# A change to a kernel

A Trainium2 kernel in raw Bass. Each change is traced through the code before it is run; then its result is given, and at the end why.

## The inputs

The reference program's inputs, by name, type and shape:

~~~text
x: float32 [32, 32, 512]
ctx_1024: float32 [32, 257, 512]
mask_Bx1xS2_if1: int32 [32, 1, 257]
L0_xattn_Wq: float32 [512, 512]
L0_xattn_bq: float32 [512]
L0_xattn_Wk: float32 [512, 512]
L0_xattn_bk: float32 [512]
L0_xattn_Wv: float32 [512, 512]
L0_xattn_bv: float32 [512]
L0_xattn_Wo: float32 [512, 512]
L0_xattn_bo: float32 [512]
L0_attn_qkv_weights: float32 [512, 1536]
L0_ffn_q_w: float32 [512, 512]
L0_ffn_q_b: float32 [512]
L0_ffn_k_w: float32 [512, 256]
L0_ffn_k_b: float32 [256]
L0_ffn_v_w: float32 [512, 256]
L0_ffn_v_b: float32 [256]
L0_ffn_o_w: float32 [512, 512]
L0_ffn_o_b: float32 [512]
L0_ffn_router_w: float32 [512, 8]
L0_ffn_router_b: float32 [8]
L0_ffn_w1: float32 [8, 512, 1024]
L0_ffn_b1: float32 [8, 1024]
L0_ffn_w2: float32 [8, 1024, 512]
L0_ffn_b2: float32 [8, 512]
L1_attn_Wq: float32 [2, 128, 512]
L1_attn_Wk: float32 [128, 512]
L1_attn_Wv: float32 [128, 512]
L1_attn_Wo: float32 [512, 256]
L1_ffn_router_w: float32 [8, 512]
L1_ffn_w1: float32 [8, 512, 2048]
L1_ffn_w2: float32 [8, 2048, 512]
~~~

## The kernel

This version passes the check below. Parts that the changes do not touch are left out, as marked.

~~~python
from contextlib import ExitStack
import numpy as np
import concourse.bass as bass
from concourse import mybir
F32 = mybir.dt.float32
F32R = mybir.dt.float32r
I32 = mybir.dt.int32
U32 = mybir.dt.uint32
ALU = mybir.AluOpType
ACT = mybir.ActivationFunctionType
X = mybir.AxisListType.X
ds = bass.ds
P = 128
B, S, D = 32, 32, 512
# ... lines 15 to 18 left out
NB = P // S
SL = 4
H, DH = 16, 32
G = 4
LAT, KPH = 256, 16
E = 8
ST = 2 * B * S // P + E - 1
F0, F1 = 1024, 2048
HS = 128
# ... lines 28 to 32 left out
for _name, _n in (("ident", P), ("ones", P), ("before", P), ("eye_tile", T * 32),
                  ("causal", S), ("cos", HS), ("sin", HS), ("block_causal", P),
# ... lines 35 to 39 left out
def tables():
# ... lines 41 to 47 left out
    theta = np.float32(10000.0) ** (np.float32(-2.0) * np.arange(0, HS, 2, dtype=np.float32) / np.float32(HS))
# ... lines 49 to 75 left out
class Core:
    def __init__(self, nc, ctx, A):
        self.nc, self.A = nc, A
        self.sb = lambda name, shape, dt=F32: ctx.enter_context(nc.sbuf_tensor(name, shape, dt))
        self.x = self.sb("x", [P, T, D])
        self.rows = self.sb("rows", [P, T, D])
# ... lines 82 to 88 left out
        dram = lambda name, rows: nc.dram_tensor(name, [rows, D], F32, kind="Internal").ap()
        self.rows_out = dram("rows_out", (T + 1) * P)
        self.sums = [dram(f"sums{n}", (T + 1) * P) for n in range(2)]
        self.v_last = nc.dram_tensor("v_last", [B, D], F32, kind="Internal").ap()
# ... lines 93 to 95 left out
def phase_cross0(nc, core):
# ... lines 97 to 100 left out
    with ExitStack() as ctx:
        sb = lambda name, shape, dt=F32: ctx.enter_context(nc.sbuf_tensor("c0_" + name, shape, dt))
        sem = semaphores(nc, ctx, "c0_")
        pb = lambda name, banks: ctx.enter_context(nc.psum_tensor("c0_" + name, [P, banks, 512], F32))
        wq, wo = sb("wq", [P, K, D]), sb("wo", [P, K, D])
        wk, wv = core.rows[:, 0:K, :], core.rows[:, K:2 * K, :]
        wkh, wkl, wvh, wvl = (sb(n, [P, K, D], F32R) for n in ("wkh", "wkl", "wvh", "wvl"))
        zero = sb("zero", [P, D])
        bq, bk = sb("bq", [P, G]), sb("bk", [P, G])
        bv, bo = sb("bv", [P, D]), sb("bo", [P, D])
# ... lines 111 to 118 left out
        xn = sb("xn", [P, D])
# ... lines 120 to 122 left out
        v = sb("v", [P, 2, 2, D])
        vlast = sb("vlast", [B, D])
# ... lines 125 to 129 left out
        o = sb("o", [P, D])
        oT = sb("oT", [P, K, P])
        KV = pb("KV", 3)
        SC = pb("SC", 2)
# ... lines 134 to 170 left out
        def _(sp):
# ... lines 172 to 204 left out
            for spare in (core.rows_out, *core.sums):
# ... lines 206 to 256 left out
        def _(dve):
# ... lines 258 to 296 left out
            dve.tensor_tensor(klast[:].rearrange("p b g -> p g b"), SC[:, 0, 0:G * B].rearrange("p (g b) -> p g b", g=G),
# ... lines 298 to 307 left out
            def tile(j, first=False, last=False):
# ... lines 309 to 313 left out
                for b in range(NB):
                    i, s = NB * j + b, b % 2
                    more = not (last and b == NB - 1)
                    for hf in range(2):
                        heads = slice(2 * hf, 2 * hf + 2)
                        dve.drain()
                        dve.wait_ge(scores_ready, 2 * i + hf + 1)
                        dve.scalar_tensor_tensor(sm[:, s, heads, :], SC[:, :, 0:SK], float(DH) ** -0.5,
# ... lines 322 to 324 left out
                        dve.tensor_reduce(nmax[:, s, heads], sm[:, s, heads, :], X, ALU.max, negate=True)\
# ... lines 326 to 360 left out
        def _(act):
# ... lines 362 to 365 left out
            def copy_t(out, u, bank):
                act.wait_ge(t_ready, u)
                act.activation(out, TB[:, bank, 0:out.free_size()], ACT.Copy).then_inc(t_free[bank], 1)
            def high_ctx(r, loads, slot, e):
                act.wait_ge(ctx_in[r], 16 * loads)
                act.activation(ctxh[:, slot, :, e, :], raw[:, r], ACT.Copy).then_inc(ctx_high, 1)
            act.wait_ge(wk_in, 16)
            act.activation(wkh[:], wk, ACT.Copy).then_inc(w_high, 1)
# ... lines 374 to 376 left out
            act.activation(wvh[:], wv, ACT.Copy).then_inc(w_high, 1)
# ... lines 378 to 410 left out
        def _(pe):
            def free(bank, v):
# ... lines 413 to 418 left out
            def make_q(v):
                free(0, v)
# ... lines 421 to 435 left out
            def scores(i, b, hf):
                pe.wait_ge(masked, 2 * i + hf + 1)
                pe.sem_inc(scores_begun, 1)
                for g in range(G):
                    for r in range(2 * hf, 2 * hf + 2):
                        rows = slice(S * r, S * r + S)
                        op = pe.matmul(SC[S * g:S * g + S, r % 2, 0:SK], qT[rows, g, b, :], kT[rows, b // 2, b % 2, g, :],
# ... lines 443 to 458 left out
            for g in range(G):
                for k in range(K):
                    op = pe.matmul(SC[:, 0, B * g:B * g + B], wk[:, k, P * g:P * g + P], lastT[:, k, :],
# ... lines 462 to 467 left out
            def turn(j, n):
                free(n % 2, USES // 2 * j + n // 2)
# ... lines 470 to 475 left out
            def output(j, n):
                turn(j, n)
                free(0, USES // 2 * j + (n - 1) // 2 + 1)
# ... lines 479 to 486 left out
            def tile(j, first=False, last=False):
                for b in range(NB):
                    i, s = NB * j + b, b % 2
                    slot = (b // 2 + 1) % 2
                    keys, values = not (last and b >= 2), not (last and b == NB - 1)
# ... lines 492 to 516 left out
                    if values:
# ... lines 518 to 526 left out
                    if values:
# ... lines 528 to 547 left out
def phase_self0(nc, core):
    A, x, tab = core.A, core.x, core.tab
    with ExitStack() as ctx:
# ... lines 551 to 554 left out
        CHUNKS = ("Q", "K", "V", "LQK", "LV", "OUT")
        DEEP = {c: K for c in CHUNKS} | {"OUT": 2}
        WIDE = {c: D for c in CHUNKS} | {"LV": LAT}
        raw = {c: sb("raw" + c, [P, DEEP[c], WIDE[c]]) for c in CHUNKS}
        high = {c: sb("high" + c, [P, DEEP[c], WIDE[c]], F32R) for c in CHUNKS}
        low = {c: sb("low" + c, [P, DEEP[c], WIDE[c]], F32R) for c in CHUNKS}
        latb, latob = sb("latb", [P, LC]), sb("latob", [P, D])
# ... lines 562 to 564 left out
        xn = [sb(f"xn{n}", [P, D]) for n in range(2)]
        xh, xl = ([sb(f"{a}{n}", [P, K, P], F32R) for n in range(2)] for a in ("xh", "xl"))
        qT, kn, vn = sb("qT", [P, H, 32]), sb("kn", [P, D]), sb("vn", [P, D])
# ... lines 568 to 575 left out
        SC = [ctx.enter_context(nc.psum_tensor(f"s0_SC{n}", [P, 512], F32)) for n in range(2)]
        PV = ctx.enter_context(nc.psum_tensor("s0_PV", [P, 512], F32))
        PIECES = {c: K if c in "QKV" else 1 for c in CHUNKS}
        chunk_in = {c: [sem(f"in{c}{i}") for i in range(PIECES[c])] for c in CHUNKS}
        chunk_high, chunk_low = {c: sem("high" + c) for c in CHUNKS}, {c: sem("low" + c) for c in CHUNKS}
        biases_in, mhalf_set, rows_stored = sem("biases_in"), sem("mhalf_set"), sem("rows_stored")
        var_ready, rstd_ready, xn_ready, xh_ready = ([sem(f"{a}{n}") for n in range(2)] for a in ("var_ready", "rstd_ready", "xn_ready", "xh_ready"))
        made, free = ([sem(f"{a}{n}") for n in range(5)] for a in ("made", "free"))
# ... lines 584 to 590 left out
        BANK = {"Q": 0, "K": 1, "V": 2, "XT1": 3, "LQK": 4, "LV": 0, "AOT": 1, "XT0": 2, "OUT": 3, "LG": 1, "ROWST": 4}
        ORDER = (("Q", 0), ("K", 0), ("V", 0), ("XT1", 1), ("LQK", 1), ("AOT", 2), ("XT0", -1), ("LV", 1), ("OUT", 2), ("LG", 4), ("ROWST", 3))
        LAST_ORDERS = {T + 1: (("LG", 4), ("ROWST", 3), ("AOT", 2), ("LG", 3), ("OUT", 2)), T + 2: (("ROWST", 3), ("LG", 3))}
        PERIODS = range(-1, T + 1)
        place, counts = {}, [0] * 5
        for j in range(-1, T + 3):
            for name, lag in LAST_ORDERS.get(j, ORDER):
                if 0 <= j - lag < T:
                    counts[BANK[name]] += 1
                    place[name, j - lag] = (BANK[name], counts[BANK[name]])
        def bank(name, t):
            return R[:, place[name, t][0], :]
        def wait_made(eng, name, t):
            eng.wait_ge(made[place[name, t][0]], place[name, t][1])
        def wait_read(eng, name, t):
            eng.wait_ge(free[place[name, t][0]], place[name, t][1])
        def piece(a, c, i):
            return a[c][:, i:i + 1, :] if PIECES[c] > 1 else a[c][:]
        def is_tile(t):
            return 0 <= t < T
        block = ctx.enter_context(nc.Block())
        @block.sync
        def _(sp):
            for c in ("Q", "K", "V"):
                n = "QKV".index(c)
                for k in range(K):
                    sp.dma_start(raw[c][:, k, :], A["wqkv"][P * k:P * k + P, D * n:D * n + D]).then_inc(chunk_in[c][k], 16)
# ... lines 618 to 629 left out
        def _(pool):
# ... lines 631 to 636 left out
            def low_chunk(c):
                pool.wait_ge(chunk_high[c], 1)
                pool.tensor_tensor(piece(low, c, 0), piece(raw, c, 0), piece(high, c, 0).bitcast(F32), ALU.subtract).then_inc(chunk_low[c], 1)
# ... lines 640 to 650 left out
        def _(dve):
            by_head = lambda a: a.rearrange("p (h k) -> p h k", h=H)
            flat = lambda a: a.rearrange("p h k -> p (h k)")
# ... lines 654 to 667 left out
            def low_x(n, t):
                dve.wait_ge(xh_ready[n], t + 1)
                dve.tensor_tensor(xl[n][:].rearrange("p k n -> p (k n)"), bank(f"XT{n}", t),
                                  xh[n][:].rearrange("p k n -> p (k n)").bitcast(F32), ALU.subtract)\
                   .then_inc(free[place[f"XT{n}", t][0]], 1)
            def low_chunk(c, first=0, last=K):
                for i in range(first, last):
                    dve.wait_ge(chunk_high[c], i + 1)
                    dve.tensor_tensor(piece(low, c, i), piece(raw, c, i), piece(high, c, i).bitcast(F32), ALU.subtract)\
                       .then_inc(chunk_low[c], 1)
            def add_heads(t):
                dve.wait_ge(pv_made[0], t + 1)
                dve.drain()
                dve.tensor_tensor(hm[:], by_head(PV[:]), ri[0][:].unsqueeze(2).to_broadcast([P, H, DH]), ALU.mult).then_inc(heads_read, 1)
                dve.drain()
                dve.tensor_tensor(x[:, t, :], x[:, t, :], flat(hm[:]), ALU.add)
                variance(1, t)
            def query_T(t):
                wait_made(dve, "Q", t)
                dve.transpose(flat(qT[:]), bank("Q", t)).then_inc(free[place["Q", t][0]], 1)
            def latent_heads(t):
                dve.wait_ge(pv_made[1], t + 1)
                dve.drain()
                dve.tensor_tensor(ao[:].rearrange("p (h k) -> p h k", h=H), PV[:, 0:LAT].rearrange("p (h k) -> p h k", h=H),
                                  ri[1][:].unsqueeze(2).to_broadcast([P, H, KPH]), ALU.mult).then_inc(ao_ready, 1)
            def latent_query_key(t):
# ... lines 694 to 699 left out
                dve.tensor_tensor(lkn[:], bank("LQK", t)[:, LAT:2 * LAT], latb[:, LAT:2 * LAT], ALU.add)\
                   .then_inc(free[place["LQK", t][0]], 1)
                dve.drain()
                dve.transpose(flat(lqT[:]), flat(qpad[:]))
                dve.transpose(lkT[:], lkn[:]).then_inc(lqT_ready, 1)
            def latent_value(t):
                wait_made(dve, "LV", t)
                dve.tensor_tensor(lvn[:], bank("LV", t)[:, 0:LAT], latb[:, 2 * LAT:LC], ALU.add).then_inc(free[place["LV", t][0]], 1)
            def shift0(t):
                dve.wait_ge(sc_made[0], t + 1)
                dve.scalar_tensor_tensor(sm[0][:], by_head(SC[0][:]), float(DH) ** -0.5,
# ... lines 711 to 715 left out
            def shift1(t):
                dve.wait_ge(sc_made[1], t + 1)
                dve.tensor_reduce(nm[1][:], by_head(SC[1][:]), X, ALU.max, negate=True)
                dve.drain()
                dve.tensor_tensor(sm[1][:], by_head(SC[1][:]), nm[1][:].unsqueeze(2).to_broadcast([P, H, S]), ALU.add)\
                   .then_inc(shifted[1], 1)
            def exps(n, t):
                dve.wait_ge(exp_done[n], t + 1)
                dve.transpose(flat(pT[n][:]), flat(sm[n][:])).then_inc(pT_ready[n], 1)
# ... lines 725 to 727 left out
            def low_ao(t):
                dve.wait_ge(aoh_ready, t + 1)
                dve.tensor_tensor(aol[:].rearrange("p k n -> p (k n)"), bank("AOT", t)[:, 0:LAT],
                                  aoh[:].rearrange("p k n -> p (k n)").bitcast(F32), ALU.subtract).then_inc(free[place["AOT", t][0]], 1)
            def output(t):
                wait_made(dve, "OUT", t)
                dve.tensor_tensor(core.rows[:, t, :], bank("OUT", t), latob[:], ALU.add).then_inc(free[place["OUT", t][0]], 1)
            def logits(t):
                wait_made(dve, "LG", t)
                dve.tensor_tensor(lg[:, t, :], bank("LG", t)[:, 0:E], rb[:], ALU.add).then_inc(free[place["LG", t][0]], 1)
            for j in PERIODS:
# ... lines 739 to 777 left out
                if is_tile(j - 4):
                    logits(j - 4)
                if is_tile(j - 1):
                    exps(1, j - 1)
            logits(T - 3)
            latent_heads(T - 1)
            low_ao(T - 1)
            logits(T - 2)
            output(T - 1)
            logits(T - 1)
# ... lines 788 to 799 left out
        def _(act):
            def high_chunk(c, first=0, last=None):
                for i in range(first, last or PIECES[c]):
                    act.wait_ge(chunk_in[c][i], 16)
                    act.activation(piece(high, c, i), piece(raw, c, i), ACT.Copy).then_inc(chunk_high[c], 1)
            def copy(name, t, out):
                wait_made(act, name, t)
                act.activation(out, bank(name, t), ACT.Copy).then_inc(free[place[name, t][0]], 1)
            def high_x(n, t):
                wait_made(act, f"XT{n}", t)
                act.activation(xh[n][:].rearrange("p k n -> p (k n)"), bank(f"XT{n}", t), ACT.Copy).then_inc(xh_ready[n], 1)
            def high_ao(t):
                wait_made(act, "AOT", t)
                act.activation(aoh[:].rearrange("p k n -> p (k n)"), bank("AOT", t)[:, 0:LAT], ACT.Copy).then_inc(aoh_ready, 1)
# ... lines 814 to 816 left out
            def rows_T(t):
                wait_made(act, "ROWST", t)
                act.activation(rowsT[:].rearrange("p k n -> p (k n)"), bank("ROWST", t), ACT.Copy).then_inc(free[place["ROWST", t][0]], 1)
            for j in PERIODS:
                if is_tile(j):
                    if j == 0:
                        high_chunk("V")
                    copy("K", j, kn[:])
                    copy("V", j, vn[:])
# ... lines 826 to 843 left out
                if is_tile(j - 3):
                    rows_T(j - 3)
            rows_T(T - 2)
            high_ao(T - 1)
            rows_T(T - 1)
# ... lines 849 to 851 left out
        def _(pe):
            def open_bank(name, t):
                b, n = place[name, t]
                if n > 1:
                    pe.wait_ge(free[b], n - 1)
            def transposes(name, t, src, count):
# ... lines 858 to 860 left out
                op.then_inc(made[place[name, t][0]], 1)
            def project(name, t, i, x_high, x_low, low_ready):
# ... lines 863 to 869 left out
                if i < 2 * deep:
                    op = pe.matmul(out, x_high[:, i // 2, :], (low, high)[i % 2][name][:, i // 2, :], start=(i == 0), stop=False)
                else:
                    op = pe.matmul(out, x_low[:, i - 2 * deep, :], high[name][:, i - 2 * deep, :], start=False, stop=(i == 3 * deep - 1))
                if i == 3 * deep - 1:
                    op.then_inc(made[place[name, t][0]], 1)
            def self_project(name, t, i):
                if name == "Q" and i == 0:
                    pe.wait_ge(xh_ready[0], t + 1)
                project(name, t, i, xh[0], xl[0], lambda: wait_read(pe, "XT0", t))
            def latent_project(name, t, i):
                if name == "LQK" and i == 0:
                    pe.wait_ge(xh_ready[1], t + 1)
                project(name, t, i, xh[1], xl[1], lambda: wait_read(pe, "XT1", t))
# ... lines 884 to 887 left out
            def heads(out, w, h, lhs, rhs, done):
                for b in range(NB):
                    rows = slice(S * b, S * b + S)
                    op = pe.matmul(out[rows, w * h:w * h + w], lhs[rows, h, :], rhs(rows), start=(h == 0), stop=(h == H - 1),
                                   skip_group_check=True)
                if h == H - 1:
                    op.then_inc(done, 1)
            def scores(t, h):
# ... lines 896 to 900 left out
                heads(SC[0], 32, h, qT, lambda rows: kn[rows, 32 * h:32 * h + 32], sc_made[0])
            def sums(t, h):
                if h == 0:
                    wait_read(pe, "V", t)
                    pe.wait_ge(pT_ready[0], t + 1)
                    if t > 1:
                        pe.wait_ge(ao_ready, t - 1)
                heads(PV, 32, h, pT[0], lambda rows: vn[rows, 32 * h:32 * h + 32], pv_made[0])
            def latent_scores(t, h):
# ... lines 910 to 913 left out
                heads(SC[1], 32, h, lqT, lambda rows: lkT[rows, 32 * (h // 2):32 * (h // 2) + 32], sc_made[1])
            def latent_sums(t, h):
# ... lines 916 to 919 left out
                heads(PV, KPH, h, pT[1], lambda rows: lvn[rows, KPH * h:KPH * h + KPH], pv_made[1])
            def logits(t):
                open_bank("LG", t)
                wait_read(pe, "ROWST", t)
                for k in range(K):
                    op = pe.matmul(bank("LG", t)[:, 0:E], rowsT[:, k, :], rw[:, k, :], start=(k == 0), stop=(k == K - 1))
                op.then_inc(made[place["LG", t][0]], 1)
            def rows_T(t):
                wait_read(pe, "OUT", t)
                transposes("ROWST", t, core.rows[:, t, :], K)
# ... lines 930 to 932 left out
            def x_T(n, t):
                pe.wait_ge(xn_ready[n], t + 1)
                transposes(f"XT{n}", t, xn[n], K)
            for j in PERIODS:
# ... lines 937 to 939 left out
                if is_tile(j - 1):
                    for h in range(H):
                        sums(j - 1, h)
# ... lines 943 to 951 left out
                if is_tile(j - 1):
                    x_T(1, j - 1)
# ... lines 954 to 961 left out
                if is_tile(j + 1):
                    x_T(0, j + 1)
# ... lines 964 to 972 left out
                if is_tile(j - 4):
                    if j == 4:
                        pe.wait_ge(biases_in, BIASES)
                    logits(j - 4)
                if is_tile(j - 3):
                    rows_T(j - 3)
            logits(T - 3)
            rows_T(T - 2)
# ... lines 981 to 983 left out
            logits(T - 2)
            for i in range(6):
                out_project(T - 1, i)
            rows_T(T - 1)
            logits(T - 1)
def phase_mixture(nc, core, n, F, biased, eps, scale, inputs=None, out=None):
# ... lines 990 to 997 left out
    with ExitStack() as ctx:
# ... lines 999 to 1014 left out
        if biased:
            b1 = sb("b1", [P, E, NF])
            b2, b2r = sb("b2", [3 * 32, D]), sb("b2r", [3 * 32, D], F32R)
# ... lines 1018 to 1020 left out
        w2h, w2l = sb("w2h", [P, NF, D], F32R), sb("w2l", [P, NF, D], F32R)
# ... lines 1022 to 1027 left out
        values = hl if n else sb("values", [P, 2 * T, 3 * ST + 1], F32R)
        lane_hot = (hh[:, 0:T, :], hh[:, T:2 * T, :]) if n else (hh[:, 0:T, :], hl[:, 0:T, :])
        tile_hot = core.rows[:, 7, 0:2 * T * ST].rearrange("p (i m) -> p i m", m=ST)
        row_told, gate_told = values[:, 0:2 * T, 0:ST + 1], values[:, 0:2 * T, ST + 1:3 * ST + 1]
        token_hot = w1l[:, 0, 0:T * P].rearrange("p (t n) -> p t n", n=P)
        yh, yl = w1h[:, 0, 0:D], w1h[:, 1, 0:D]
# ... lines 1034 to 1087 left out
        def _(sp):
# ... lines 1089 to 1093 left out
            def loads(e, first):
                for q in range(PIECES):
# ... lines 1096 to 1103 left out
                    if first and q == RING - 1:
                        sp.dma_start(core.sums[n][0:T * P, :].rearrange("(t p) d -> p t d", p=P), x[:]).then_inc(sums_set, 16)
# ... lines 1106 to 1112 left out
            for t in range(T):
                sp.dma_start(x[:, t, :], core.sums[n][P * t:P * t + P, :]).then_inc(x_in[t], 16)
# ... lines 1115 to 1120 left out
        def _(dve):
# ... lines 1122 to 1216 left out
            def splits(e, first):
                if not first:
                    before = dve.value_load(core.tiles_before[0:1, ds(e, 1)], min_val=0, max_val=ST)
                for q in range(PIECES):
                    is_w1, c, k = piece(q)
                    if is_w1:
                        high, low = (w[:, k:k + 2, 512 * c:512 * c + 512] for w in (w1h, w1l))
                    else:
                        high, low = (w[:, 4 * c + k:4 * c + k + 2, :] for w in (w2h, w2l))
# ... lines 1226 to 1230 left out
                    else:
                        dve.tensor_copy(high, stage[:, q % RING])
                        dve.drain()
                    dve.tensor_tensor(low, stage[:, q % RING], high.bitcast(F32), ALU.subtract).then_inc(split, 1)
# ... lines 1235 to 1262 left out
        def _(pool):
# ... lines 1264 to 1273 left out
            def scatter(m):
# ... lines 1275 to 1279 left out
                pool.indirect_dma_start(core.sums[n], bass.IndirectOffsetOnAxis(ap=core.row_of[:, m:m + 1], axis=0),
# ... lines 1281 to 1308 left out
        def _(act):
            def high_x(m):
                act.wait_ge(xT_made, m + 1)
                act.activation(xh[:].rearrange("p k n -> p (k n)"), XP[:, 0, :], ACT.Copy).then_inc(xh_made, 1)
            def copy_x(m):
                act.wait_ge(xT_made, m + 1)
                act.activation(xf, XP[:, 0, :], ACT.Copy).then_inc(xf_made, 1)
            def ahead(m, c, e):
# ... lines 1317 to 1319 left out
                act.activation(h[c % 2], HP[:, c % 2, :], ACT.Copy).then_inc(h_copied, 1)
                if opens_next(m, c):
                    high_x(m + 1)
            def middle(m, c, e):
# ... lines 1324 to 1333 left out
                act.activation(hh[:, 4 * c:4 * c + 4, :].rearrange("p k n -> p (k n)"), g[c % 2], ACT.Copy).then_inc(hh_made, 1)
            def end(m, c, e):
                if c == NC - 1 and isinstance(m, int) and m == ST - 1:
                    act.wait_ge(token_hot_made, 1)
                    act.wait_ge(y_part, NC * m + 2 * NC)
                    act.activation(yh, YP[:, 0, :], ACT.Copy, scale=core.gate_of[:, m:m + 1]).then_inc(yh_made, 1)
                elif c == NC - 1:
# ... lines 1341 to 1344 left out
                    act.activation(y, YP[:, 0, :], ACT.Copy, scale=core.gate_of[:, ds(m, 1)]).then_inc(y_copied, 1)
            act.sem_inc(y_copied, 1)
            for q in range(RING):
                is_w1, c, k = piece(q)
                act.wait_ge(piece_in[q], 16)
                act.activation(w1h[:, k:k + 2, 512 * c:512 * c + 512], stage[:, q], ACT.Copy).then_inc(first_high, 1)
            if biased:
                for c in range(2):
                    act.wait_ge(mixT_made, c + 1)
                    act.activation(mixT[:, 4 * c:4 * c + 4, :].rearrange("p t n -> p (t n)"), TP[0:96, c, :], ACT.Copy)\
# ... lines 1355 to 1361 left out
        def _(pe):
            flat = lambda a: a.rearrange("p t e -> p (t e)")
            pe.wait_ge(picked, 1)
            pe.matmul(RP[:, 0, 0:TE + E], tab("before"), flat(scan[0][:, 4:4 + T + 1, :]), start=True, stop=False)
            pe.wait_ge(scanned, 1)
            pe.matmul(RP[:, 0, 0:TE + E], tab("ones"), flat(scan[3][:, 3:3 + T + 1, :]), start=False, stop=True).then_inc(counted, 1)
# ... lines 1368 to 1381 left out
            def rows_T(m):
                pe.wait_ge(rows_in, 16 * m + 16)
                for k in range(K):
                    op = pe.transpose(XP[:, 0, P * k:P * k + P], xg[:, P * k:P * k + P], tab("ident"))
                op.then_inc(xT_made, 1)
            def ahead(m, c, e):
                if opens_next(m, c):
                    rows_T(m + 1)
# ... lines 1390 to 1427 left out
            rows_T(0)
# ... lines 1429 to 1442 left out
class ContextInputs:
    def __init__(self, nc, ctx, A):
# ... lines 1445 to 1447 left out
        self.wqkvh, self.wqkvl = sb("wqkvh", [P, K, 4 * HS], F32R), sb("wqkvl", [P, K, 4 * HS], F32R)
        self.wo, self.rw = sb("wo", [P, 2, D]), sb("rw", [P, K, E])
        self.ctxl = sb("ctxl", [3 * B, D])
        self.ctxT = sb("ctxT", [P, 2, NB, K, SKP])
        self.stage = sb("stage", [P, NB, 2, D])
# ... lines 1453 to 1462 left out
    def load(self, sp):
# ... lines 1464 to 1467 left out
        for i in range(3):
            sp.dma_start(self.ctxl[B * i:B * i + B, :], self.A["ctx"].rearrange("b k d -> b (k d)")[:, (SK - 1) * D:SK * D])\
# ... lines 1470 to 1478 left out
    def split_weights(self, dve):
        high, low = (w[:].rearrange("p k n -> p (k n)") for w in (self.wqkvh, self.wqkvl))
        dve.wait_ge(self.raw_in, 16)
        dve.tensor_copy(high, self.raw)
        dve.drain()
        dve.tensor_tensor(low, self.raw, high.bitcast(F32), ALU.subtract).then_inc(self.weights_split, 1)
def phase_layer1(nc, core, inputs):
    A, x, tab = core.A, core.x, core.tab
    with ExitStack() as ctx:
        sb = lambda name, shape, dt=F32: ctx.enter_context(nc.sbuf_tensor("l1_" + name, shape, dt))
        sem = semaphores(nc, ctx, "l1_")
        W3 = 3 * HS
        FAR_T, FAR_N = 3, 3
        flat = lambda a: a.rearrange("p k n -> p (k n)")
# ... lines 1493 to 1495 left out
        ctxn = [inputs.stage] + [sb(f"ctxn{n}", [P, NB, 2, D]) for n in range(1, FAR_N)]
        mhalf = sb("mhalf", [P, 1])
        stats, mv, veps, rstd = ([sb(f"{a}{n}", [P, w]) for n in range(3)] for a, w in (("stats", 6), ("mv", 2), ("veps", 1), ("rstd", 1)))
        woh, wol = sb("woh", [P, 2, D], F32R), sb("wol", [P, 2, D], F32R)
        xn, xT0 = [sb(f"xn{n}", [P, D]) for n in range(2)], sb("xT0", [P, K, P])
# ... lines 1501 to 1503 left out
        lastT, ctxl3 = sb("lastT", [3 * B, P], F32R), sb("ctxl3", [3 * B, D], F32R)
        fm, fs, fi, ex = sb("fm", [P, 1]), sb("fs", [P, 1]), sb("fi", [P, 1]), sb("ex", [P, D])
        t1, t2, r = sb("t1", [P, W3]), sb("t2", [P, W3]), sb("r", [P, W3])
        v = [sb(f"v{n}", [P, HS]) for n in range(2)]
        rT, sm, pT = sb("rT", [P, 3, P]), sb("sm", [P, 2, P]), sb("pT", [P, 2, P])
        nm, rs, ri = sb("nm", [P, 2]), sb("rs", [P, 2]), sb("ri", [P, 2])
        o, rowsT = sb("o", [P, 2, HS]), sb("rowsT", [P, K, P])
        oh, ol = sb("oh", [P, 2, P], F32R), sb("ol", [P, 2, P], F32R)
        lg, lmax, lsum, linv = sb("lg", [P, T, E]), sb("lmax", [P, T]), sb("lsum", [P, T]), sb("linv", [P, T])
        R = ctx.enter_context(nc.psum_tensor("l1_R", [P, 8, 512], F32))
        weights_in = inputs.weights_in
        WEIGHTS = 16 * 5
        ctxT_in, ctxn_in = [sem(f"ctxT_in{t}") for t in range(T)], [inputs.ctxn0_in] + [sem(f"ctxn_in{t}") for t in range(1, T)]
        mhalf_set, rows_stored = sem("mhalf_set"), sem("rows_stored")
        var_ready, rstd_ready, xn_ready = ([sem(f"{a}{n}") for n in range(3)] for a in ("var_ready", "rstd_ready", "xn_ready"))
        made, free = ([sem(f"{a}{n}") for n in range(8)] for a in ("made", "free"))
        lsl_ready, fmax, fexp, r_made, shifted, exp_done = (
# ... lines 1521 to 1534 stand in the diff
                if 0 <= j - lag < (EARLY if name in ("ROWST", "LG") else T)]
        for name, t in uses + list(TAIL):
            b = (0 if t > EARLY and t % 2 == 0 else 5) if name in ("ROWST", "LG") else BANK[name]
            counts[b] += 1
            place[name, t] = (b, counts[b])
        def bank(name, t):
            return R[:, place[name, t][0], :]
        def wait_made(eng, name, t):
            eng.wait_ge(made[place[name, t][0]], place[name, t][1])
        def wait_read(eng, name, t):
            eng.wait_ge(free[place[name, t][0]], place[name, t][1])
        def is_tile(t):
            return 0 <= t < T
        block = ctx.enter_context(nc.Block())
        @block.sync
        def _(sp):
# ... lines 1551 to 1561 left out
            for t in range(T - FAR_T):
                wait_made(sp, "LS", t)
                load_ctxT(t + FAR_T)
                wait_made(sp, "LO", t)
# ... lines 1566 to 1595 left out
        def _(dve):
# ... lines 1597 to 1606 left out
            def norm0(t):
                variance(0, t)
                if t > 0:
                    wait_made(dve, "XT0", t - 1)
                normed(0, t, xn[0][:])
            def low_x(t):
                dve.wait_ge(xh_ready, t + 1)
                dve.tensor_tensor(flat(xl[:]), bank("XT1", t), flat(xh[:]).bitcast(F32), ALU.subtract).then_inc(free[place["XT1", t][0]], 1)
            def low_o(t):
                dve.wait_ge(oh_ready, t + 1)
                dve.tensor_tensor(flat(ol[:]), bank("OT", t)[:, 0:2 * P], flat(oh[:]).bitcast(F32), ALU.subtract)\
                   .then_inc(free[place["OT", t][0]], 1)
            def last_score(t):
                wait_read(dve, "LS", t)
# ... lines 1621 to 1629 left out
            def feature_max(t):
                wait_made(dve, "LO", t)
                dve.tensor_reduce(fm[:], bank("LO", t), X, ALU.max, negate=True).then_inc(fmax, 1)
            def feature_softmax(t):
                dve.wait_ge(fexp, t + 1)
                dve.reciprocal(fi[:], fs[:])
                dve.drain()
                dve.scalar_tensor_tensor(x[:, t, :], ex[:], fi[:, 0:1], x[:, t, :], ALU.mult, ALU.add)
                variance(1, t)
            def rotate(t):
                wait_made(dve, "QKV", t)
                q = bank("QKV", t)[:, 0:W3]
                pair = lambda a: a.rearrange("p (h i c) -> p h i c", h=3, c=2)
                wide = lambda name: tab(name).rearrange("p (i c) -> p i c", c=2).unsqueeze(1)
                dve.tensor_tensor(t1[:].rearrange("p (h i) -> p h i", h=3), q.rearrange("p (h i) -> p h i", h=3),
                                  tab("cos").unsqueeze(1).to_broadcast([P, 3, HS]), ALU.mult)
                for c in range(2):
                    dve.tensor_tensor(pair(t2[:])[:, :, :, c], pair(q)[:, :, :, 1 - c],
# ... lines 1648 to 1654 stand in the diff
                                         tab("block_causal").unsqueeze(1).to_broadcast([P, 2, P]), ALU.mult, ALU.add)\
                   .then_inc(free[place["SC", t][0]], 1)
                dve.drain()
                dve.tensor_reduce(nm[:], sm[:], X, ALU.max, negate=True).then_inc(shifted, 1)
            def heads(t):
                dve.wait_ge(exp_done, t + 1)
                dve.reciprocal(ri[:], rs[:])
                wait_made(dve, "PV", t)
                dve.drain()
                dve.tensor_tensor(o[:], bank("PV", t)[:, 0:2 * HS].rearrange("p (h c) -> p h c", h=2),
                                  ri[:].unsqueeze(2).to_broadcast([P, 2, HS]), ALU.mult).then_inc(free[place["PV", t][0]], 1)
            def add_output(t):
                wait_made(dve, "WO", t)
                dve.tensor_tensor(x[:, t, :], x[:, t, :], bank("WO", t), ALU.add).then_inc(free[place["WO", t][0]], 1)
            def logits(t):
                wait_made(dve, "LG", t)
                dve.tensor_copy(lg[:, t, :], bank("LG", t)[:, 0:E]).then_inc(free[place["LG", t][0]], 1)
            norm0(0)
            for j in PERIODS:
                if is_tile(j - 3):
                    add_output(j - 3)
                if is_tile(j):
# ... lines 1677 to 1695 stand in the diff
                    logits(j - 3)
                if is_tile(j - 1):
                    softmax(j - 1)
                if is_tile(j):
# ... lines 1700 to 1723 stand in the diff
            dve.tensor_reduce(lmax[:], lg[:], X, ALU.max, negate=True)
            dve.drain()
            dve.tensor_tensor(lg[:], lg[:], wide8(lmax), ALU.add).then_inc(lshift, 1)
            dve.wait_ge(lexp, 1)
            dve.tensor_reduce(lsum[:], lg[:], X, ALU.add)
            dve.drain()
            dve.reciprocal(linv[:], lsum[:])
            dve.drain()
            dve.tensor_tensor(core.probs[:], lg[:], wide8(linv), ALU.mult)
        @block.scalar
        def _(act):
            def copy(name, t, out, w):
                wait_made(act, name, t)
                act.activation(out, bank(name, t)[:, 0:w], ACT.Copy).then_inc(free[place[name, t][0]], 1)
            def high(name, t, out, w, ready):
                wait_made(act, name, t)
                act.activation(out, bank(name, t)[:, 0:w], ACT.Copy).then_inc(ready, 1)
            def scores(t):
                wait_made(act, "LS", t)
                act.activation(ls[:], bank("LS", t)[:, 0:SK], ACT.Copy, scale=float(D) ** -0.5).then_inc(free[place["LS", t][0]], 1)
            def scores_T(t):
                wait_made(act, "LT", t)
                act.activation(lastT[:], bank("LT", t)[0:3 * B, 2 * P:3 * P], ACT.Copy)
                act.activation(flat(lT[:]), bank("LT", t)[:, 0:2 * P], ACT.Copy).then_inc(free[place["LT", t][0]], 1)
            def feature_exp(t):
                act.wait_ge(fmax, t + 1)
                act.activation(ex[:], bank("LO", t), ACT.Exp, bias=fm[:, 0:1], accum_out=fs[:, 0:1]).then_inc(free[place["LO", t][0]], 1)
                act.drain()
                act.sem_inc(fexp, 1)
            def exps(t):
                act.wait_ge(shifted, t + 1)
                for hd in range(2):
                    act.activation(sm[:, hd, :], sm[:, hd, :], ACT.Exp, bias=nm[:, hd:hd + 1], accum_out=rs[:, hd:hd + 1])
                act.drain()
# ... lines 1758 to 1798 stand in the diff
        @block.tensor
        def _(pe):
            def open_bank(name, t):
                b, n = place[name, t]
                if n > 1:
                    pe.wait_ge(free[b], n - 1)
            def done(name, t, op):
                op.then_inc(made[place[name, t][0]], 1)
            def transposes(name, t, src, count):
                open_bank(name, t)
                for k in range(count):
                    op = pe.transpose(bank(name, t)[:, P * k:P * k + P], src[:, P * k:P * k + P], tab("ident"))
                done(name, t, op)
# ... lines 1812 to 1825 left out
            def x_T(n, t):
                pe.wait_ge(xn_ready[n], t + 1)
                transposes(f"XT{n}", t, xn[n], K)
            def scores(t):
                open_bank("LS", t)
                wait_read(pe, "XT0", t)
# ... lines 1832 to 1836 left out
                for k in range(K):
                    for b in range(NB):
                        rows = slice(S * b, S * b + S)
                        op = pe.matmul(bank("LS", t)[rows, 0:SK], xT0[:, k, rows], ctxT[t % FAR_T][:, b, k, 0:SK],
                                       start=(k == 0), stop=(k == K - 1))
                done("LS", t, op)
            def scores_T(t):
                open_bank("LT", t)
                wait_read(pe, "LS", t)
                for k in range(2):
                    pe.transpose(bank("LT", t)[:, P * k:P * k + P], ls[:, P * k:P * k + P], tab("ident"))
                pe.wait_ge(lsl_ready, t + 1)
                done("LT", t, pe.transpose(bank("LT", t)[0:3 * B, 2 * P:3 * P], lsl[:], tab("ident")))
            def linear(t):
                open_bank("LO", t)
                wait_read(pe, "LT", t)
                if t == 0:
                    pe.wait_ge(last_split, 1)
                pe.matmul(bank("LO", t), lastT[:], ctxl3[:], start=True, stop=True, skip_group_check=True)
                pe.wait_ge(ctxn_in[t], 16 * NB)
                for k in range(2):
                    for b in range(NB):
                        rows = slice(S * b, S * b + S)
                        op = pe.matmul(bank("LO", t)[rows, :], lT[:, k, rows], ctxn[t % FAR_N][:, b, k, :], start=False, stop=(k == 1),
                                       skip_group_check=True)
                done("LO", t, op)
            def qkv(t):
# ... lines 1864 to 1866 left out
                split_product("QKV", t, (xh, xl), (wqkvh, wqkvl), K, "XT1")
            def rotated_T(t):
                pe.wait_ge(r_made, t + 1)
                transposes("RT", t, r, 3)
            def head_scores(t):
                open_bank("SC", t)
                wait_read(pe, "RT", t)
                for hd in range(2):
                    op = pe.matmul(bank("SC", t)[:, P * hd:P * hd + P], rT[:, hd, :], rT[:, 2, :], start=True, stop=True)
                done("SC", t, op)
            def exps_T(t):
                pe.wait_ge(exp_done, t + 1)
                transposes("PTT", t, flat(sm[:]), 2)
            def sums(t):
                open_bank("PV", t)
                wait_read(pe, "PTT", t)
                wait_read(pe, "QKV", t)
                for hd in range(2):
                    op = pe.matmul(bank("PV", t)[:, HS * hd:HS * hd + HS], pT[:, hd, :], v[t % 2][:], start=True, stop=True)
                done("PV", t, op)
            def heads_T(t):
                wait_read(pe, "PV", t)
                transposes("OT", t, flat(o[:]), 2)
            def out(t):
                pe.wait_ge(oh_ready, t + 1)
                if t == 0:
                    pe.wait_ge(w_low, 1)
                split_product("WO", t, (oh, ol), (woh, wol), 2, "OT")
            def rows_T(t):
                pe.wait_ge(xn_ready[2], t + 1)
                transposes("ROWST", t, core.rows[:, t, :], K)
            def logits(t):
                wait_read(pe, "ROWST", t)
                product("LG", t, [rowsT[:, k, :] for k in range(K)], [rw[:, k, :] for k in range(K)], E)
# ... lines 1901 to 1952 stand in the diff
    with ExitStack() as ctx:
        core = Core(nc, ctx, A)
        phase_cross0(nc, core)
        if stop >= 1:
            phase_self0(nc, core)
        if stop >= 2:
            with ExitStack() as early:
                inputs = ContextInputs(nc, early, A)
                phase_mixture(nc, core, 0, F0, True, 1e-8, 0.3, inputs=inputs)
                if stop >= 3:
                    phase_layer1(nc, core, inputs)
        if stop >= 5:
# ... lines 1965 to 1975 left out
def layout(**inputs):
# ... lines 1977 to 1980 left out
    ctxT = np.zeros((B, D, SKP), ctx.dtype)
    ctxT[:, :, :SK] = ctx.transpose(0, 2, 1)
    heads = lambda w: w.reshape(w.shape[:-1] + (H, DH))[..., :KPH].reshape(w.shape[:-1] + (LAT,))
    d = {
        "tables": tables(),
        "x": c(a["x"].reshape(B * S, D)),
# ... lines 1987 to 1994 left out
        "lat_w": c(np.concatenate([heads(a["L0_ffn_q_w"]), a["L0_ffn_k_w"], a["L0_ffn_v_w"]], axis=1)),
        "lat_b": c(np.concatenate([heads(a["L0_ffn_q_b"]), a["L0_ffn_k_b"], a["L0_ffn_v_b"]])),
# ... lines 1997 to 1999 left out
        "wqkv1": c(np.concatenate([a["L1_attn_Wq"].reshape(2 * HS, D), a["L1_attn_Wk"], a["L1_attn_Wv"]], axis=0).T),
# ... lines 2001 to 2005 left out
def kernel(**inputs):
# ... lines 2007 to 2011 left out
    out = nc.dram_tensor("out", (B, S, D), F32, kind="ExternalOutput").ap()
# ... lines 2013 to 2015 left out
~~~

## The check

Each version is built for the chip and then run in the instruction-level simulator with its race detector on. The run must end, and the outputs must be finite and agree with the reference within bounds. A version can fail by a data race, a semaphore race, a deadlock, NaN or inf, wrong values, a read of memory that it has not written, or a refusal by the build. The simulator fills memory that was never written with NaN and refuses most reads of bytes that still belong to an earlier tile.

## Change 1, to the kernel above

~~~diff
--- before.py
+++ after.py
@@ -1521,14 +1521,14 @@
             sem(a) for a in ("lsl_ready", "fmax", "fexp", "r_made", "shifted", "exp_done"))
         lshift, lexp = sem("lshift"), sem("lexp")
         w_high, w_low, xh_ready, oh_ready, last_split = (sem(a) for a in ("w_high", "w_low", "xh_ready", "oh_ready", "last_split"))
-        BANK = {"LS": 0, "XT1": 1, "PTT": 2, "LT": 3, "XT0": 4, "QKV": 6, "PV": 2, "LO": 7, "OT": 1,
-                "RT": 3, "SC": 4, "WO": 6}
-        ORDER = (("LS", 0), ("XT1", 1), ("PTT", 2), ("XT0", -1), ("LT", 0), ("QKV", 1), ("ROWST", 3), ("PV", 2), ("LO", 0),
-                 ("OT", 2), ("RT", 1), ("LG", 3), ("WO", 2), ("SC", 1))
+        BANK = {"LS": 0, "XT0": 7, "XT1": 1, "PTT": 2, "LT": 3, "PV": 2, "QKV": 6, "OT": 1, "LO": 7,
+                "RT": 3, "WO": 6, "SC": 4}
+        ORDER = (("LS", 0), ("XT0", -1), ("XT1", 1), ("PTT", 2), ("LT", 0), ("PV", 2), ("QKV", 1), ("ROWST", 3), ("OT", 2),
+                 ("LO", 0), ("RT", 1), ("WO", 2), ("LG", 3), ("SC", 1))
         EARLY = 3
-        TAIL = (("XT1", 7), ("PTT", 6), ("ROWST", 3), ("QKV", 7), ("PV", 6), ("LG", 3), ("RT", 7), ("OT", 6), ("ROWST", 4),
-                ("SC", 7), ("WO", 6), ("LG", 4), ("PTT", 7), ("ROWST", 5), ("PV", 7), ("LG", 5), ("OT", 7), ("WO", 7),
-                ("ROWST", 6), ("LG", 6), ("ROWST", 7), ("LG", 7))
+        TAIL = (("XT1", 7), ("PTT", 6), ("ROWST", 3), ("PV", 6), ("QKV", 7), ("OT", 6), ("LG", 3), ("RT", 7), ("WO", 6),
+                ("ROWST", 4), ("SC", 7), ("LG", 4), ("ROWST", 5), ("PTT", 7), ("LG", 5), ("PV", 7), ("ROWST", 6), ("OT", 7),
+                ("LG", 6), ("WO", 7), ("ROWST", 7), ("LG", 7))
         PERIODS = range(-1, T)
         place, counts = {}, [0] * 8
         uses = [(name, j - lag) for j in PERIODS for name, lag in ORDER
@@ -1648,7 +1648,6 @@
                                       wide("sin")[:, :, :, c].to_broadcast([P, 3, HS // 2]), ALU.mult)
                 dve.drain()
                 dve.tensor_tensor(r[:], t1[:], t2[:], ALU.add).then_inc(r_made, 1)
-                dve.tensor_copy(v[t % 2][:], bank("QKV", t)[:, W3:W3 + HS]).then_inc(free[place["QKV", t][0]], 1)
             def softmax(t):
                 wait_made(dve, "SC", t)
                 dve.scalar_tensor_tensor(sm[:], bank("SC", t)[:, 0:2 * P].rearrange("p (h k) -> p h k", h=2), float(HS) ** -0.5,
@@ -1677,19 +1676,19 @@
                     last_score(j)
                 if is_tile(j - 1):
                     low_x(j - 1)
+                if is_tile(j - 2):
+                    heads(j - 2)
                 if is_tile(j - 3):
                     variance(2, j - 3)
                     normed(2, j - 3, core.rows[:, j - 3, :])
+                if is_tile(j - 1):
+                    rotate(j - 1)
+                if is_tile(j - 2):
+                    low_o(j - 2)
+                if is_tile(j):
+                    feature_max(j)
                 if is_tile(j + 2):
                     norm0(j + 2)
-                if is_tile(j - 1):
-                    rotate(j - 1)
-                if is_tile(j - 2):
-                    heads(j - 2)
-                if is_tile(j):
-                    feature_max(j)
-                if is_tile(j - 2):
-                    low_o(j - 2)
                 if is_tile(j):
                     feature_softmax(j)
                 if 0 <= j - 3 < EARLY:
@@ -1700,24 +1699,24 @@
                     normed(1, j, xn[1][:])
             add_output(5)
             low_x(7)
+            heads(6)
             variance(2, 5)
             normed(2, 5, core.rows[:, 5, :])
             rotate(7)
-            heads(6)
+            low_o(6)
             logits(3)
-            low_o(6)
             softmax(7)
             add_output(6)
+            logits(4)
             variance(2, 6)
             normed(2, 6, core.rows[:, 6, :])
-            logits(4)
+            logits(5)
             heads(7)
-            logits(5)
             low_o(7)
+            logits(6)
             add_output(7)
             variance(2, 7)
             normed(2, 7, core.rows[:, 7, :])
-            logits(6)
             logits(7)
             wide8 = lambda a: a[:].unsqueeze(2).to_broadcast([P, T, E])
             dve.drain()
@@ -1758,41 +1757,48 @@
                 act.sem_inc(exp_done, 1)
             def rows_T(t):
                 copy("ROWST", t, flat(rowsT[:]), D)
+            def values(t):
+                wait_made(act, "QKV", t)
+                act.activation(v[t % 2][:], bank("QKV", t)[:, W3:W3 + HS], ACT.Copy).then_inc(free[place["QKV", t][0]], 1)
             for j in PERIODS:
                 if is_tile(j):
                     scores(j)
+                if is_tile(j + 1):
+                    copy("XT0", j + 1, flat(xT0[:]), D)
                 if is_tile(j - 1):
                     high("XT1", j - 1, flat(xh[:]), D, xh_ready)
                 if is_tile(j - 2):
                     copy("PTT", j - 2, flat(pT[:]), 2 * P)
-                if is_tile(j + 1):
-                    copy("XT0", j + 1, flat(xT0[:]), D)
                 if is_tile(j):
                     scores_T(j)
                 if j == -1:
                     act.wait_ge(weights_in, WEIGHTS)
                     act.activation(ctxl3[:], ctxl[:], ACT.Copy).then_inc(w_high, 1)
                     act.activation(flat(woh[:]), flat(wo[:]), ACT.Copy).then_inc(w_high, 1)
+                if is_tile(j - 1):
+                    values(j - 1)
                 if 0 <= j - 3 < EARLY:
                     rows_T(j - 3)
                 if is_tile(j - 2):
                     high("OT", j - 2, flat(oh[:]), 2 * P, oh_ready)
+                if is_tile(j - 1):
+                    copy("RT", j - 1, flat(rT[:]), W3)
                 if is_tile(j):
                     feature_exp(j)
                 if is_tile(j - 1):
-                    copy("RT", j - 1, flat(rT[:]), W3)
                     exps(j - 1)
             high("XT1", 7, flat(xh[:]), D, xh_ready)
             copy("PTT", 6, flat(pT[:]), 2 * P)
             rows_T(3)
+            values(7)
+            high("OT", 6, flat(oh[:]), 2 * P, oh_ready)
             copy("RT", 7, flat(rT[:]), W3)
-            high("OT", 6, flat(oh[:]), 2 * P, oh_ready)
             rows_T(4)
             exps(7)
+            rows_T(5)
             copy("PTT", 7, flat(pT[:]), 2 * P)
-            rows_T(5)
+            rows_T(6)
             high("OT", 7, flat(oh[:]), 2 * P, oh_ready)
-            rows_T(6)
             rows_T(7)
             act.wait_ge(lshift, 1)
             act.activation(lg[:], lg[:], ACT.Exp).then_inc(lexp, 1)
@@ -1901,52 +1907,52 @@
             for j in PERIODS:
                 if is_tile(j):
                     scores(j)
+                if is_tile(j + 1):
+                    x_T(0, j + 1)
                 if is_tile(j - 1):
                     x_T(1, j - 1)
                 if is_tile(j - 2):
                     exps_T(j - 2)
-                if is_tile(j + 1):
-                    x_T(0, j + 1)
                 if is_tile(j):
                     scores_T(j)
+                if is_tile(j - 2):
+                    sums(j - 2)
                 if is_tile(j - 1):
                     qkv(j - 1)
                 if 0 <= j - 3 < EARLY:
                     rows_T(j - 3)
                 if is_tile(j - 2):
-                    sums(j - 2)
+                    heads_T(j - 2)
                 if is_tile(j):
                     linear(j)
+                if is_tile(j - 1):
+                    rotated_T(j - 1)
                 if is_tile(j - 2):
-                    heads_T(j - 2)
-                if is_tile(j - 1):
-                    rotated_T(j - 1)
+                    out(j - 2)
                 if 0 <= j - 3 < EARLY:
                     logits(j - 3)
-                if is_tile(j - 2):
-                    out(j - 2)
                 if is_tile(j - 1):
                     head_scores(j - 1)
             x_T(1, 7)
             exps_T(6)
             rows_T(3)
+            sums(6)
             qkv(7)
-            sums(6)
+            heads_T(6)
             logits(3)
             rotated_T(7)
-            heads_T(6)
+            out(6)
             rows_T(4)
             head_scores(7)
-            out(6)
             logits(4)
+            rows_T(5)
             exps_T(7)
-            rows_T(5)
+            logits(5)
             sums(7)
-            logits(5)
+            rows_T(6)
             heads_T(7)
+            logits(6)
             out(7)
-            rows_T(6)
-            logits(6)
             rows_T(7)
             logits(7)
 def build(nc, A, out, stop=5):
~~~

### Trace

1. The hunks, in order.
- BANK/ORDER/TAIL: XT0 moves from PSUM bank 4 to bank 7 (shared with LO), and SC keeps bank 4 alone. The per-period and tail orders are permuted.
- `rotate`: the DVE copy of QKV columns 384:512 into `v[t % 2]` goes, along with its `free[6]` increment.
- DVE loop: `heads`, `rotate`, `low_o`, `feature_max` and `norm0` are reordered.
- DVE tail: `heads(6)`, `low_o(6)`, `logits(4..6)` move.
- ACT: new `values(t)` waits for made QKV, copies into `v`, increments `free[6]`; XT0, RT and the tail copies move.
- PE: the loop and tail are permuted.

2. Does the placement table match the PE order? ORDER reads LS, XT0, XT1, PTT, LT, PV, QKV, ROWST, OT, LO, RT, WO, LG, SC. The PE loop runs scores, x_T(0), x_T(1), exps_T, scores_T, sums, qkv, rows_T, heads_T, linear, rotated_T, out, logits, head_scores: the same. TAIL has 22 entries from XT1 7 to LG 7, and the PE tail calls agree one by one, including ROWST 5, PTT 7, LG 5, PV 7, ROWST 6, OT 7, LG 6, WO 7.

3. Bank 7 counts. Period -1: XT0(0)=1. Period 0: XT0(1)=2, LO(0)=3. Period 3: XT0(4)=8, LO(3)=9. Period 7: only LO(7)=16. `linear(3)` waits `free[7]` >= 8, met by ACT `copy("XT0", 4, ...)`. x_T(0,4) waits for 7, met by `feature_exp(2)`. `norm0(t)` waits for made XT0(t-1), so `xn[0]` is not overwritten early. `xT0` is rewritten only after made XT0(j+1), which PE signals after `scores(j)`; matmuls complete in program order.

4. Can bank 6 counts be met by the wrong increment? Increments now come from ACT (QKV) and DVE (WO). Each use opens with `pe.wait_ge(free[b], n - 1)`, so increment n cannot precede increment n-1. Bank 2 already mixes ACT for PTT with DVE for PV through the same guard.

5. Is `v` safe? `values(j-1)` waits for made QKV(j-1). The last reader of that slot, `sums(j-3)`, precedes `qkv(j-1)` on PE. `sums(t)` has `wait_read(pe, "QKV", t)`, now released by the ACT write of `v`. Tail: `values(7)` writes slot 1 while `sums(6)` reads slot 0, and `sums(7)` waits for free QKV(7). The ACT copy's source, destination and dtype are legal.

6. `free[6]` no longer covers the DVE reads of QKV. Can WO(j-2) overwrite them? PE runs `rotated_T(j-1)` before `out(j-2)`, and it begins with `pe.wait_ge(r_made, t + 1)`. DVE increments r_made on the add that follows `dve.drain()` after the t1/t2 reads. In the tail, `rotated_T(7)` precedes `out(6)`. The PE write is ordered.

7. Deadlock, period j. PE scores(j) leads to ACT scores and DVE last_score. x_T(0,j+1) needs norm0(j+1) from the DVE's previous period. sums(j-2) needs the ACT PTT copy, its fourth task. qkv(j-1) needs add_output(j-3) and low_x(j-1), both early on DVE. rows_T needs normed(2), which follows heads(j-2), already fed by sums. linear needs LT. rotated_T needs rotate, which precedes low_o. out needs ACT OT, values and low_o. head_scores needs RT, copied before feature_exp. Every edge points backward.

8. Deadlock, edges and tail. At j=0 and j=1 the missing tiles only remove tasks. In the tail, rows_T(5) needs normed(5), early on DVE. exps_T(7) needs exps(7), which needs softmax(7) after SC7. sums(7) needs PTT 7, copied before rows_T(6) on ACT. rows_T(6) needs normed(2,6), which follows logits(4), already made. heads_T(7) needs heads(7), after logits(5), made before sums(7). No cycle appears. The producer of `last_split` is left out.

9. Single buffers under the new orders.
- `rowsT`: each rows_T(t+1) on PE follows logits(t), tail included.
- `pT`: PTT(t) follows sums(t-1).
- `o`: PV(t) follows heads_T(t-1).
- `oh`/`ol`: OT(t) follows out(t-1).
- `rT`: RT(t) follows head_scores(t-1).
- `sm`: SC(t) follows exps_T(t-1).
- `r`: QKV(t) follows rotated_T(t-1).
- `xn[1]`: low_x(j-1) stands before normed(1, j) on DVE.

The relative order of variance 2, 0, 1 is kept, so the left-out rstd producer sees the same order. `dve.drain()` still follows logits(7).

10. What orders ACT `values(t)` against DVE `rotate(t)`? Both begin with a wait on the same value of `made[6]`: `wait_made(act, "QKV", t)` and `wait_made(dve, "QKV", t)`. For t=0: counts[6] is 1, so both are released by that increment. DVE then reads `bank("QKV", 0)[:, 0:384]` twice; ACT reads columns 384:512. All are in bank 6, all 128 partitions. No semaphore goes from one to the other: ACT waits on nothing that rotate signals until RT, and rotate waits on nothing from ACT after made.

11. Does this matter when both only read? The Trainium skill's "PSUM — Partial Sum Buffer" page states that two engines on one bank and quadrant at once raise PSUM_COLLISION, ScalarE read with VectorE read included, at disjoint columns too, and that the readers get wrong data. The removed copy ran on DVE behind the rotate reads, so bank 6 had one reader engine.

12. Do the other PSUM pairs share this exposure? XT1: low_x waits `xh_ready`. OT: low_o waits `oh_ready`. LO: feature_exp waits `fmax`. Each pair is ordered by a semaphore, so QKV is the only printed layer-1 bank with two unordered reader engines. It repeats for t=0..7. If ACT arrives late, after scores_T or another task, the overlap may shrink, but nothing forbids it.

13. Weighing. Placement, deadlock, `v` and WO all close by quoted lines. The open place is the DVE/ACT pair on bank 6, released together from the first QKV tile. The forecast is an unordered same-bank access, a PSUM bank conflict. The main doubt is whether the detector counts two reads; if it does not, the version should pass.

Verdict before the run: it fails with a data race (chance of passing: 44 in 100).

### Result

The version failed with a data race.

~~~text
PsumBankConflict: PSUM bank conflict (core 0): Activation READ(l1_R) and the earlier DVE READ(l1_R) both use PSUM bank 6, partitions 0-31, and nothing orders them: the earlier instruction is DVE instruction #1019 and engine Activation is only synchronized with DVE instructions through #1016.
Prior Instruction I-8544 : DVE TensorTensor out=[dt.float32@l1_t2_set+1:[[384, 128], [2, 192]]] in=[dt.float32@l1_R_set+3072:[[4096, 128], [2, 192]], dt.float32@table_set+801:[[1319, 128], [0, 3], [2, 64]]] op=AluOpType.mult 
Current Instruction I-9016 : ACT Activation wait:S[l1_made6]>=1 out=[dt.float32@l1_v0_set:[[128, 128], [1, 128]]] in=[dt.float32@l1_R_set+3456:[[4096, 128], [1, 128]], 0, 1, 0] func=ActivationFunctionType.Copy  update:S[l1_free6]++1
~~~

## Trying a fix

Step 10 found it: DVE #1019 is the t2 multiply in `rotate(0)`, and the Activation read is `values(0)`, released by `l1_made6` >= 1. `values` must also wait for `r_made`, which follows both DVE reads; no other printed layer-1 bank has this slip.

~~~diff
--- before.py
+++ after.py
@@ -1760,4 +1760,5 @@
             def values(t):
                 wait_made(act, "QKV", t)
+                act.wait_ge(r_made, t + 1)
                 act.activation(v[t % 2][:], bank("QKV", t)[:, W3:W3 + HS], ACT.Copy).then_inc(free[place["QKV", t][0]], 1)
             for j in PERIODS:
~~~

`r_made` rises on the add behind `dve.drain()`, so both reads of QKV columns 0 to 383 precede the ACT read for every t. The new risk is a deadlock: ACT now stops until `rotate(t)`, but the printed DVE work before it needs only earlier ACT copies, in the tail too. No bank count changes. What remains is a left-out rstd producer or a second fault hidden behind the first. Chance of passing: 88 in 100.

The patched version passed the check.

The run confirms that the added wait cures the fault; the patched version was not run on a chip. ACT gives up the overlap with `rotate`, and waits for its add too; an increment on the last `t2` multiply would order the reads. "Both DVE reads" are three instructions: one multiply into `t1` reads columns 0 to 383, and two into `t2` read half of them each. DVE #1019 is the second of those two, since its output starts at `l1_t2_set+1`. "Needs only earlier ACT copies" is false: `heads` waits on `exp_done`, from `exps`.

## Why change 1 failed

The deciding rule is that two engines may not use one PSUM bank and quadrant at once, reads and disjoint columns included. The check applies it, and the Trainium skill's PSUM page states it. Before the change the `v` copy stood on DVE behind the multiplies, so queue order on one engine protected the bank.

A chip could be harmed: that page measures PSUM_COLLISION and wrong data for ScalarE and VectorE reads that overlap in time. How often these two would overlap is not run.

The trace in hindsight. The forecast was right. Steps 10 and 11 decided it, with the missing order and the rule for two readers.

The first result settles the doubt in step 13: the detector counts two reads.

Step 8 left the producer of `last_split` open, and step 9 leaned on the left-out rstd producer. Neither bears on this fault, and the patched version passed with both unchanged.

To carry over. When a PSUM read or write moves from one engine to another, list the other engines that read or write that bank in the same quadrants, and find what orders each pair. Two reads at disjoint columns of one bank and quadrant conflict too if they overlap in time, and a shared wait on the producer orders neither reader against the other.
